# A change to a kernel

A Trainium2 kernel in raw Bass. Each change is traced through the code before it is run; then its result is given, and at the end why.

## The inputs

The reference program's inputs, by name, type and shape:

~~~text
L0_attn_hidden_states: float32 [4, 2048, 256]
L0_attn_Wq: float32 [256, 256]
L0_attn_bq: float32 [256]
L0_attn_Wk: float32 [256, 256]
L0_attn_bk: float32 [256]
L0_attn_Wv: float32 [256, 256]
L0_attn_bv: float32 [256]
L0_attn_Wproj: float32 [16, 256]
L0_attn_log_bandwidth: float32 [16]
L0_ffn_gate_w: float32 [256, 64]
L0_ffn_shared_gate_w: float32 [256, 1]
L0_ffn_shared_gate_up_w: float32 [256, 1024]
L0_ffn_shared_down_w: float32 [512, 256]
L0_ffn_expert_gate_up_w: float32 [64, 256, 256]
L0_ffn_expert_down_w: float32 [64, 128, 256]
~~~

## The kernel

This version passes the check below. Parts that the changes do not touch are left out, as marked.

~~~python
import itertools
import concourse.bass as bass
from concourse import mybir
from contextlib import ExitStack
fp32 = mybir.dt.float32
u32 = mybir.dt.uint32
i32 = mybir.dt.int32
ALU = mybir.AluOpType
ACT = mybir.ActivationFunctionType
AX = mybir.AxisListType
NB, NT, C, H, D = 4, 2048, 256, 16, 16
KB = NT // 128
NE, CAP, TOPK = 64, 128, 8
NI, NS = 128, 512
TOK = NB * NT
NTILE = TOK // 128
NZB = 5
NTB = 10
VW = KB * C + 16
SLOTS = 256
WEIGHTS = {"fst": 10, "fn": 7, "xT": 7, "v": 7, "z": 8, "zT": 3, "cst": 10, "cn": 7, "xst": 10, "hn": 7, "hT": 7, "lg": 4,
           "rm": 15, "re": 8, "sc": 14, "sm": 5, "sg": 4, "gu": 7, "dn": 4, "S": 2}
PARTS = {"S": 1, "xT": 1, "hT": 1, "mT": 1, "zT": 1, "v": 2, "z": 32, "lg": 4, "gu": 2, "dn": 2}
LAG = 3
PLACES = [
# ... lines 26 to 42 left out
def plan():
    return [filled(q, s, s.count("c")) for q, s in enumerate(PLACES)]
# ... lines 45 to 60 left out
def entries():
    o = []
    for q, (kbs, own, slots) in enumerate(plan()):
        for kind, kb, j in slots:
            if kind in ("a", "b"):
                o += [(q, kind, kb, j), (q, kind, kb, j + 1)]
            else:
                o += [(q, "c", kb, j), (q, "m", kb, j)]
    return o
def view(a, offset, dims):
    return bass.AP(a.tensor, a.offset + offset, [list(a.ap[0])] + [list(d) for d in dims])
def rows_at(blk):
    return 13 + 10 * blk
def rest_at(blk):
    return 51 + 49 * blk
def front_at(f, blk):
    return 7 + 100 * (f - 1) + 9 * blk
def z_at(f, tt):
    return front_at(f, 3) + 21 + 11 * tt // 4
def timetable(b):
# ... lines 81 to 84 left out
    if b:
        p = b - 1
        for k in range(4):
# ... lines 88 to 98 left out
            for m in range(4):
                g = r + 19 + 6 * m
                pe += [(g + 3 * up + c, ("gu", p, k, m, up), c) for up in range(2) for c in range(2)]
                ac += [(g + 7, "gu", p, k, m)]
                dv += [(g + 8, "gu", p, k, m)]
            for i in range(4):
                pe += [(r + 46 + 2 * i + h, ("dn", p, k, i), h) for h in range(2)]
                dv += [(r + 51 + 2 * i, "dn", p, k, i)]
    for f in range(1, NB if b == 0 else 0):
        for k in range(4):
            r = front_at(f, k)
# ... lines 110 to 113 left out
            for i in range(2):
                pe += [(r + 13 + 3 * i + t, ("v", f, k, i), t) for t in range(2)]
                dv += [(r + 18 + 3 * i, "v", f, k, i)]
                sy += [(r + 19 + 3 * i, "vs", f, k, i)]
        if f < NB - 1:
            for tt in range(16):
                pe += [(z_at(f, tt) + 2 * c, ("z", f), 2 * tt + c) for c in range(2)]
# ... lines 121 to 125 left out
    if b == 1:
        f = NB - 1
        for h in range(32):
            pe += [(8 + 11 * h // 8, ("z", f), h)]
# ... lines 130 to 132 left out
        sy += [(61, "zq", f)]
    if b == NB - 1:
        sy += [(206 + 2 * k, "a", b, k) for k in range(2)]
    if b + 1 < NB:
        sy += [(212 + 4 * kb + (22 if kb > 7 else 0), "vl", b + 1, kb) for kb in range(KB)]
    for n in range(NZB, NB * H):
        if (n - NZB) // H == b:
            s = 64 * ((n - NZB) % H // 4) + (57, 58, 62, 63)[(n - NZB) % 4]
# ... lines 141 to 145 left out
def bank_uses():
    use, fills = {}, [0] * 8
    def take(unit, k):
        use[unit] = (k, fills[k])
        fills[k] += 1
    ring = 0
# ... lines 152 to 159 left out
    ring = 0
    for b in range(NB):
        for e in timetable(b)[0]:
            if e[2:] in ((), (0,)):
# ... lines 164 to 182 left out
def fused_units():
    return [("M", p, hh, cc, j) for p in range(2) for hh in range(2) for cc in range(2) for j in range(4)]
def front0_order():
    m = fused_units()
    x = [[("xT", 0, k, 0), ("xT", 0, k, 1)] for k in range(4)]
    o = m[0:16] + x[0] + m[16:24] + x[1] + m[24:32] + x[2] + x[3]
    return o + [("bias",), ("z", 0), ("v", 0, 0, 0), ("v", 0, 0, 1), ("zT", 0)] + [("v", 0, k, i) for k in range(1, 4) for i in range(2)]
def gate_units(b, k):
    return [("gu", b, k, m, up) for m in range(4) for up in range(2)]
def tail_first():
    b = NB - 1
    hT = [[(("hT", b, k, c), 4 + c) for c in range(2)] for k in range(4)]
    lg = [(("lg", b, k), (6, 7, 3, 6)[k]) for k in range(4)]
    mT = [(("mT", b, k), (7, 4, 5, 6)[k]) for k in range(4)]
    gate = [(("gu", b, 0, m, 0), (7, 4, 5, 6)[m]) for m in range(4)]
    up = [(("gu", b, 0, m, 1), m) for m in range(4)]
    o = hT[0] + [lg[0], up[0]] + hT[1] + [up[1]] + hT[2] + [lg[1]] + hT[3] + [mT[0], lg[2], mT[1], lg[3], up[2], mT[2], up[3]]
    return o + [mT[3]] + gate
def tail_middle():
    b = NB - 1
    return [(("pv",), 7), (("fs", 0, 0), 5), (("dn", b, 0, 0), 4), (("fs", 0, 1), 6), (("dn", b, 0, 1), 3), (("dn", b, 0, 2), 2),
            (("dn", b, 0, 3), 1)]
def tail_shared():
    b = NB - 1
    o = []
    for k in range(1, 4):
        o += gate_units(b, k) + [("dn", b, k, i) for i in range(4)]
    return o
def shared_in_step(n):
    o = tail_shared()
    return [u for i, u in enumerate(o) if 1 + 60 * i // len(o) == n]
def slots_in_step(n):
    return [(g, i) for g in range(1, 8) for i in range(2) if n == (3 * i if g == 1 else 8 * g - 10 + 4 * i)]
def hits_in_step(n):
    return [(c, i) for c in range(1, 4) for i in range(2) if n == 16 * c - 14 + 4 * i]
def tail_order():
    o = []
    for n in range(-1, NE + 1):
        o += shared_in_step(n) + [("fs", g, i) for g, i in slots_in_step(n)]
    return o
class Pace:
    def __init__(self, entries):
        self.entries, self.at = entries, 0
    def due(self, slot):
        o = []
        while self.at < len(self.entries) and self.entries[self.at][0] <= slot:
            o.append(self.entries[self.at][1:])
            self.at += 1
        return o
class Count:
    def __init__(self):
        self.n = 0
    def up(self, k=1):
        self.n += k
        return self.n
def build(nc, x, Wq, bq, Wk, bk, WvT, bv, WpT, lbw, gates_w, sgu_w, sdn_w, egu_w, edn_w, out):
    with ExitStack() as ctx:
        pe, act, dve, pool, sp = nc.tensor, nc.scalar, nc.vector, nc.gpsimd, nc.sync
        def sb(name, shape, dt=fp32):
            return ctx.enter_context(nc.sbuf_tensor(name, shape, dt))
        def dram(name, shape):
            return nc.dram_tensor(name, shape, fp32, kind="Internal").ap()
        def sem(name):
            return ctx.enter_context(nc.semaphore(name))
        ZQ = dram("zq_rows", (NB, H, H, 128))
        VD = dram("v_rows", (TOK, C))
        MD = dram("fused_w", (16, 128, 1024))
        XH = dram("h_rows", (TOK + 128, C + NE))
        X1 = dram("x1_rows", (TOK, C))
        Y = [dram(f"y_rows{i}", (TOK + 128, C)) for i in range(2)]
        CUM = dram("cum_rows", (NE, NTILE, 128))
        TB = sb("TB", [128, 9 * NT])
        ZB = sb("ZB", [128, 6 * NT])
        V = sb("V", [128, VW])
        ctxn = sb("ctxn", [128, KB, C])
        scr = sb("scr", [128, 4608])
        XF = sb("XF", [128, 2, NT])
# ... lines 260 to 275 left out
        qb = sb("qb", [128, 2])
        nzk = [sb(f"nzk{i}", [128, C]) for i in range(NB)]
        mhalf = sb("mhalf", [128, 4])
        ebase = sb("ebase", [128, 1])
        st6 = [sb(f"st6{i}", [128, 4, 6]) for i in range(5)]
        mv = [sb(f"mv{i}", [128, 4, 2]) for i in range(5)]
        nrs = [sb(f"nrs{i}", [128, 4]) for i in range(4)]
        mrs = sb("mrs", [128, 16 * (NB - 1)])
        nb = [sb(f"nb{i}", [128, 4]) for i in range(4)]
        ve = [sb(f"ve{i}", [128, 4]) for i in range(5)]
# ... lines 286 to 291 left out
        ps = [ctx.enter_context(nc.psum_tensor(f"ps{i}", [128, 512], fp32)) for i in range(8)]
        full = [sem(f"full{k}") for k in range(8)]
        empty = [sem(f"empty{k}") for k in range(8)]
        use, _ = bank_uses()
        quads, E = plan(), entries()
        begin = [[e[0] for e in E].index(q) for q in range(4 * NB)] + [len(E)]
        first_of, first_abs, first_clamp, last_of = {}, {}, {}, {}
        for e, (q, kind, kb, j) in enumerate(E):
# ... lines 300 to 325 left out
        s_xs = sem("s_xs")
# ... lines 327 to 332 left out
        q_cum = [sem(f"q_cum{i}") for i in range(4)]
# ... lines 334 to 348 left out
        BD = view(Z0, 0, [[128, 16], [1, 128]])
        BDsum = view(Z0, 2048, [[1, 128]])
        wqk = [view(Z0, 4096 + 512 * p, [[C, 2], [1, C]]) for p in range(2)]
        def fused_of(tt):
            return view(T0, 1024 * tt, [[512, 2], [1, 512]])
        def fused_piece(unit):
            _, p, hh, cc, j = unit
            return view(T0, 512 * cc + 256 * p + 128 * hh + 32 * j, [[1024, 16], [1, 32]])
        def mbuf(t):
            return view(S0, 1024 * (t % 3), [[512, 2], [1, 512]])
        def mpiece(h):
            return view(S0, 2048 + 512 * (h % 3), [[1, 512]])
        def piece_loads(h):
            return sum(t % 3 == h % 3 for t in range(32)) + h // 3 + 1
        def x_in(b, k):
            if b == 0:
                return view(ctxn[:, 0, 0:1], 1024 * k, [[512, 2], [256, 2], [1, 256]])
            return view(X0, 512 * k, [[NT, 2], [256, 2], [1, 256]])
        def xT_of(b, k):
            return XF[:, :, 512 * k:512 * k + 512]
        def logits(b, k):
            return view(S0, 260 * k if b == last else 3392, [[NE + 1, 4], [1, NE + 1]])
        def rows4(a):
            return [a[:, i, :] for i in range(4)]
        def x_rows(b, k):
            return [x_in(b, k)[:, i // 2, i % 2, :] for i in range(4)]
        last = NB - 1
        def x_of(b, k):
            return view(E0, 1024 * k, [[256, 4], [1, 256]]) if b == last else view(S0, 1024 * (k % 2), [[256, 4], [1, 256]])
        def x1_of(b, k):
            return view(T0, 1024 * k, [[256, 4], [1, 256]]) if b == last else view(S0, 0, [[256, 4], [1, 256]])
        def h_of(b, k):
            return view(T0, 4096 + 1024 * k, [[256, 4], [1, 256]]) if b == last else view(S0, 1024, [[256, 4], [1, 256]])
        def hT_of(b, k):
            return XF[:, :, 512 * k:512 * k + 512] if b == last else view(X0, 1024 * (k % 2), [[512, 2], [1, 512]])
        def before_hT(b, k):
            if b == last:
                return "dn", b - 1, 3, 3
            if k > 1:
                return "gu", b, k - 2, 3, 1
            return ("gu", b - 1, k + 2, 3, 1) if b else ("z", last)
        def act_of(b):
            return view(T0, 4096, [[512, 4], [1, 512]]) if b == last else view(X0, 2048, [[512, 4], [1, 512]])
        def y_rows(b, k):
            if b == last:
                return rows4(view(T0, 1024 * k, [[256, 4], [1, 256]]))
            return [wv_sb[:, 0, :], wv_sb[:, 1, :], view(S0, 3652, [[1, 256]]), view(S0, 3908, [[1, 256]])]
        def y_of(b, k):
            return view(T0, 1024 * k, [[256, 4], [1, 256]])
        def routing(b, k):
            base, o = (T0, 8192 + 1344 * k) if b == last else (S0, 2048)
            b64 = (TB if b == last else scr)[0:NE, 0:1]
            return (view(base, o, [[64, 4], [1, 64]]), view(base, o + 256, [[64, 4], [1, 64]]),
                    view(base, o + 512, [[65, 4], [1, 65]]), view(base, o + 772, [[8, 4], [1, 8]]),
                    view(base, o + 804, [[1, 4]]), view(base, o + 808, [[1, 4]]), view(b64, o + 812, [[1, 512]]))
        def place(e):
            q = E[e][0]
            return 64 * (q % 4) + sum(E[i][1] != "m" for i in range(begin[q], e))
        def negated(q, i):
            return view(H0, 208 * (q % 2) + 64 * i, [[1, 64]])
        def key_column(q, which, i):
            return view(H0, 416 + 36 * (q % 2) + 12 * which + i, [[1, 1]])
        def row_used(o):
            mine = [e for e in range(begin[o // 4], begin[o // 4 + 1]) if E[e][3] == o % 4]
            a = max(e for e in mine if E[e][1] in ("a", "b"))
            m = max(e for e in mine if E[e][1] == "m")
            return [(s_abs, abs_by[a]), (s_bump, bump_by[m])]
        def piece_done(t):
            f, tt = t // 16 + 1, t % 16
            if tt == 15:
                k, m = use["z", f]
                return full[k], m + 1
            return s_zm, 15 * (f - 1) + tt + 1
        def tile_used(e):
            q, _, _, j = E[e]
            if last_of[q, j] == e:
                k, m = use["q", q, j]
                return full[k], m + 1
            return s_used, used_by[e]
        def block_used(b, kb):
            return tile_used(max(e for e in range(begin[4 * b + 3], begin[4 * b + 4]) if E[e][2] == kb))
        def tile(e):
            if e % NTB == 9:
                return ZB[:, 5 * NT:6 * NT]
            return TB[:, (e % NTB) * NT:(e % NTB + 1) * NT]
        def zrow(n):
            return ZB[:, (n % NZB) * NT:(n % NZB + 1) * NT]
        cT4 = [cT[0][:, :], cT[1][:, :], view(wv_sb[:, 0, 0:1], 0, [[1, 512]]), held[:, :]]
        CS = view(ctxn[:, 0, 0:1], 0, [[128, 32], [1, 128]])
# ... lines 438 to 447 left out
        GC = view(E0, 3008, [[128, 4], [1, 128]])
        t2_ = view(E0, 3520, [[128, 4], [1, 128]])
        order = [32 * (g % 2) + 8 * (g // 2) + i for g in range(8) for i in range(8)]
        NX = 6
        AHEAD = NX - 2
        wplace = [view(S0, 1040 + 768 * i, [[1, 768]]) for i in range(4)] + [view(T0, 14720 + 768 * i, [[1, 768]]) for i in range(2)]
        wplace += [view(T0, 6144 + 768 * i, [[1, 768]]) for i in range(2)] + [view(T0, 8192 + 768 * i, [[1, 768]]) for i in range(6)]
        NW = len(wplace)
# ... lines 456 to 462 left out
        WX = 8192
# ... lines 464 to 473 left out
        def chain_of(n):
            return n % 2
        def added_before(n):
            return sum(chain_of(i) == chain_of(n) for i in range(n))
        NF = 5
        NG = NTILE // 4
        NX1 = 9
        NY = 10
        AHEAD_Y = 8
# ... lines 483 to 488 left out
        def sync_program():
# ... lines 490 to 517 left out
            sync_tail()
        def sync_stage(what, b, k=0, i=0):
            if what == "zb":
                n, src_b, g = b, b // H, b % H
# ... lines 522 to 567 left out
            elif what == "a":
                if b == last:
                    for w in row_used(NB * H - 5):
                        sp.wait_ge(*w)
                elif k > 1:
# ... lines 573 to 583 left out
            elif what == "xl":
# ... lines 585 to 589 left out
                sp.dma_start(x1_of(b, k), X1v[4 * b + k]).then_inc(q_xl, 16)
            elif what == "x1":
                sp.wait_ge(s_xs, 4 * b + k + 1)
                sp.dma_start(X1v[4 * b + k], x1_of(b, k) if b == last else x_of(b, k)).then_inc(q_x1[k], 16)
            elif what == "h":
                sp.wait_ge(s_h, 4 * b + k + 1)
                sp.dma_start(XHv[4 * b + k][:, :, 0:C], h_of(b, k)).then_inc(q_h[k], 16)
            elif what == "cum":
                kk, m = use["mT", b, k]
                sp.wait_ge(empty[kk], m + 1)
                sp.dma_start(CUM[:, 16 * b + 4 * k:16 * b + 4 * k + 4, :].rearrange("e i t -> e (i t)"),
                             routing(b, k)[6]).then_inc(q_cum[k], 16)
            elif what == "w2":
                sp.wait_ge(s_wn, 4 * b + k + 1)
                sp.dma_start(XHv[4 * b + k][:, :, C:C + NE], routing(b, k)[0]).then_inc(q_w2[k], 16)
            elif what == "y":
                kk, m = use["dn", b, k, 3]
                sp.wait_ge(empty[kk], m + 1)
                for i in range(2):
                    src = view(y_rows(b, k)[2 * i], 0, [[256, 2], [1, 256]])
                    sp.dma_start(Yv[0][4 * b + k][:, 2 * i:2 * i + 2, :], src).then_inc(q_y, 16)
        def sync_expert(n):
            s = n % NW
            if n >= NW:
                k, m = use["ed", n - NW]
                sp.wait_ge(full[k], m + 1)
            sp.dma_start(wgu[s], egu_w[order[n]].rearrange("(k p) f -> p k f", p=128)).then_inc(q_ew[s], 16)
            sp.dma_start(wdn[s], edn_w[order[n]]).then_inc(q_ew[s], 16)
        def sync_x1(n, done):
            if n == 8:
                for i in range(4):
                    sp.dma_start(x1s[n][i], X1v[n][:, i, :]).then_inc(done, 16)
            else:
                r = x1s[n][0]
                sp.dma_start(view(r, 0, [[256, 4], [1, 256]]), X1v[n]).then_inc(done, 16)
        def sync_cum(h, i, j):
            sp.dma_start(CS[64 * h + i:64 * h + j],
                         CUM[32 * h:32 * h + 32, i:j].rearrange("e i t -> i e t")).then_inc(q_cs, 16)
        def sync_tail():
            b = last
            sp.wait_ge(*tile_used(len(E) - 1))
            for k in range(2, 4):
                sp.dma_start(x_of(b, k), xT_v[b, k]).then_inc(q_a[k], 16)
            sp.wait_ge(q_y, 384)
            for k in range(4):
                sp.wait_ge(q_h[k], 48)
                sp.wait_ge(q_w2[k], 48)
                sp.wait_ge(q_cum[k], 48)
            for n in range(6):
                sync_expert(n)
            sync_stage("x1", b, 0)
            sync_stage("h", b, 0)
            sync_stage("x1", b, 1)
            sync_stage("h", b, 1)
            sync_stage("x1", b, 2)
            sync_stage("x1", b, 3)
            for h in range(2):
                sync_cum(h, 0, 48)
            sync_stage("h", b, 2)
            sync_stage("h", b, 3)
            for k in range(4):
                sync_stage("cum", b, k)
            for k in range(3):
                sp.wait_ge(q_cum[k], 64)
            for h in range(2):
                sync_cum(h, 48, 60)
            sp.wait_ge(q_cum[3], 64)
            for h in range(2):
                sync_cum(h, 60, 64)
            for k in range(4):
                sync_stage("w2", b, k)
            for k in range(4):
                sp.wait_ge(q_x1[k], 64)
                sp.wait_ge(q_h[k], 64)
                for c in range(2):
                    kk, mm = use["hT", b, k, c]
                    sp.wait_ge(full[kk], mm + 1)
            for n in range(6, 8):
                sync_expert(n)
            for k in range(4):
                sp.wait_ge(q_w2[k], 64)
            for n in range(8, NW):
                sync_expert(n)
            for o in range(NB * H - 4, NB * H):
                for w in row_used(o):
                    sp.wait_ge(*w)
            for n in range(NW, NE):
                sync_expert(n)
                if n % 4 == 2 and n // 4 - 4 in range(NX1):
                    sync_x1(n // 4 - 4, q_px)
            sp.wait_ge(s_idx, 16)
            for n in range(NX1, NG):
                k, m = use["ed", 48 + 2 * (n - NX1)]
                sp.wait_ge(full[k], m + 1)
                sync_x1(n, q_px)
            k, m = use["dn", b, 3, 3]
            sp.wait_ge(full[k], m + 1)
            for c in range(2):
# ... lines 688 to 703 left out
        def sync_load(n, c):
            if n >= NY and c == 0:
                sp.wait_ge(q_o[n - NY], 16)
            sp.dma_start(yt[n % NY][c], Yv[c][n]).then_inc(q_f[n % NY], 16)
        def whole(out_, w, moving, start, stop):
            return pe.matmul(out_, w, moving, start=start, stop=stop)
        def columns4(out_, w, moving, start, stop):
            for c in range(4):
                r = slice(32 * c, 32 * c + 32)
                ins = pe.matmul(out_[r, :], w[:, r], moving, start=start, stop=stop)
            return ins
        def flip(unit, src4, c):
            k, m = use[unit]
            for i in range(4):
                ins = pe.transpose(ps[k][:, 128 * i:128 * i + 128], src4[i][:, 128 * c:128 * c + 128], ident[:, :])
            ins.then_inc(full[k], 1)
        def tensor_stage(unit, part=None):
            for p in range(PARTS[unit[0]]) if part is None else (part,):
                tensor_part(unit, p)
# ... lines 723 to 817 left out
        def tensor_quad_out(q, t):
            kk, mm = use["q", q, t]
            k, m = use["qt", q, t]
            pe.wait_ge(empty[kk], mm + 1)
            if m:
                pe.wait_ge(empty[k], m)
            for i in range(4):
                ins = pe.transpose(ps[k][:, 128 * i:128 * i + 128], (cT4[t] if q == 15 else cT[t % 2])[:, 128 * i:128 * i + 128],
                                   ident[:, :])
            ins.then_inc(full[k], 1)
        def tensor_fused(unit):
            k, m = use[unit]
            _, p, hh, cc, j = unit
            if m:
                pe.wait_ge(empty[k], m)
            pe.wait_ge(q_w, 224)
            r = slice(32 * j, 32 * j + 32)
            pe.matmul(ps[k][:, :], wqk[p][r, hh, 128 * cc:128 * cc + 128], BD[r, :, 32 * j:32 * j + 32],
                      start=True, stop=True).then_inc(full[k], 1)
        def tensor_bias():
            k, m = use["bias",]
            pe.wait_ge(empty[k], m)
            pe.wait_ge(s_bds, 1)
            for hh in range(2):
                pe.matmul(ps[k][:, hh:hh + 1], BDsum, bqc[:, hh:hh + 1], start=True, stop=True)
                ins = pe.matmul(ps[k][:, 128 + 128 * hh:256 + 128 * hh], view(bkc[:, hh:hh + 1], 0, [[0, 128]]), BDsum,
                                start=True, stop=True)
            ins.then_inc(full[k], 1)
# ... lines 846 to 859 left out
        def tensor_program():
            for unit in front0_order():
# ... lines 862 to 865 left out
                else:
                    tensor_stage(unit)
            upper = [min(e for e in range(begin[4 * b], begin[4 * b + 4]) if E[e][2] >= 8) for b in range(NB)]
            for b in range(NB):
                pace = Pace(timetable(b)[0])
                if b == 0:
# ... lines 872 to 893 left out
        def tensor_slots(g, i):
            h, c = g % 2, g // 2
            rows_ = slice(64 * h, 64 * h + 64)
            k, m = use["fs", g, i]
            k7, m7 = use["pk", g, i]
            pe.wait_ge(s_hit, 2 * c + i + 1)
            pe.wait_ge(empty[k], m)
            pe.wait_ge(empty[k7], m7)
            pe.wait_ge(s_pick, 1)
            e0 = 32 * h + 8 * c + 4 * i
            for j in range(4):
                e_ = 8 * c + 4 * i + j
                a = pe.matmul(ps[k][:, 128 * j:128 * j + 128], hit[rows_, e_, :], CS[rows_, e_, :], start=True, stop=True)
                d = pe.matmul(ps[7][:, 2 * (e0 + j):2 * (e0 + j) + 2], hit[rows_, e_, :], pick[rows_, :], start=True, stop=True)
            a.then_inc(full[k], 1)
            d.then_inc(full[7], 1)
        def tensor_tail():
            k, m = use["q", 15, 0]
            pe.wait_ge(empty[k], m + 1)
            for i in range(17):
                pe.matmul(ps[k][:, :], ident[:, :], wsgu[:, 0, 0:512], start=True, stop=True)
            for unit, _ in tail_first():
                tensor_stage(unit)
            k, m = use["pv",]
            pe.wait_ge(empty[k], m)
            pe.wait_ge(s_shift, 1)
            pe.wait_ge(q_cs, 96)
            pe.matmul(ps[7][:, 0:32], shift, CS[:, :, 127], start=True, stop=True).then_inc(full[7], 1)
            tensor_slots(0, 0)
            tensor_stage(("dn", last, 0, 0))
            tensor_slots(0, 1)
            for i in range(1, 4):
                tensor_stage(("dn", last, 0, i))
            for n in range(-1, NE + 1):
                if n + 1 < NE:
                    e = n + 1
                    k, m = use["et", e]
                    pe.wait_ge(empty[k], m)
                    pe.wait_ge(q_xe[e % NX], 16 * (e // NX + 1))
                    for c in range(2):
                        ins = pe.transpose(ps[k][:, 128 * c:128 * c + 128], xe[e % NX][:, 128 * c:128 * c + 128], ident[:, :])
                    ins.then_inc(full[k], 1)
                if 0 <= n < NE:
                    k, m = use["eg", n]
                    kk, mm = use["et", n]
                    pe.wait_ge(empty[k], m)
                    pe.wait_ge(empty[kk], mm + 1)
# ... lines 941 to 969 left out
        def scalar_stage(what, b, k=0, m=0):
            if what in ("xT", "hT"):
                bank, u = use[what, b, k, 1]
                act.wait_ge(full[bank], u + 1)
                if what == "hT":
                    kk, mm = use[before_hT(b, k)]
                    act.wait_ge(full[kk], mm + 1)
                dst = (xT_of if what == "xT" else hT_of)(b, k)
                act.activation(dst[:, 1, :], ps[bank][:, :], ACT.Copy).then_inc(empty[bank], 1)
            elif what == "qc":
                bank, u = use["q", 15, k]
                act.wait_ge(full[bank], u + 1)
                if k < 2:
                    kk, mm = use["qt", 14, 2 + k]
                    act.wait_ge(full[kk], mm + 1)
                elif k == 2:
                    act.wait_ge(q_y, 384)
                act.activation(cT4[k], ps[bank][:, :], ACT.Copy).then_inc(empty[bank], 1)
            elif what in ("cn", "hn"):
                act.wait_ge(s_crs if what == "cn" else s_xrs, 4 * b + k + 1)
                src = rows4(ctxn[:, 4 * k:4 * k + 4, :] if what == "cn" else x1_of(b, k))
                dst = src if what == "cn" else rows4(h_of(b, k))
                for i in range(4):
                    ins = act.activation(dst[i], src[i], ACT.Identity, bias=nb[k][:, i:i + 1], scale=rs[k][:, i:i + 1])
                ins.then_inc(s_cn if what == "cn" else s_h, 1)
            elif what == "hT2":
                kk, mm = use[before_hT(b, k)]
                act.wait_ge(full[kk], mm + 1)
                for c in range(2):
                    bank, u = use["hT", b, k, c]
                    act.wait_ge(full[bank], u + 1)
                    act.activation(hT_of(b, k)[:, c, :], ps[bank][:, :], ACT.Copy).then_inc(empty[bank], 1)
            elif what == "ex":
                act.wait_ge(s_e, 4 * b + k + 1)
                E4 = routing(b, k)[2]
                act.activation(E4, E4, ACT.Exp).then_inc(s_ex, 1)
            elif what == "gu":
                bank, u = use["gu", b, k, m, 0]
                act.wait_ge(full[bank], u + 1)
                if k and m == 0:
                    kk, mm = use["dn", b, k - 1, 3]
                    act.wait_ge(full[kk], mm + 1)
                elif m == 0 and b != last:
                    kk, mm = use[("dn", b - 1, 3, 3) if b else ("z", last)]
                    act.wait_ge(full[kk], mm + 1)
                elif m == 0:
                    for i in range(2):
                        act.wait_ge(q_h[i], 64)
                        for c in range(2):
                            kk, mm = use["hT", b, i, c]
                            act.wait_ge(full[kk], mm + 1)
                act.activation(act_of(b)[:, m, :], ps[bank][:, :], ACT.Silu).then_inc(empty[bank], 1)
        def scalar_program():
# ... lines 1023 to 1037 left out
            for unit in front0_order():
                if unit[0] == "xT" and unit[3]:
                    scalar_stage("xT", 0, unit[2])
                elif unit[0] == "M" and unit[4] != 3:
                    k, m = use[unit]
                    act.wait_ge(full[k], m + 1)
                    act.activation(fused_piece(unit), view(ps[k][:, 0:1], 0, [[32, 16], [1, 32]]), ACT.Copy).then_inc(empty[k], 1)
            for b in range(NB):
                pace = Pace(timetable(b)[2])
                act.wait_ge(s_nz, b + 1)
# ... lines 1048 to 1051 left out
                    for w in pace.due(place(e) - 1):
                        scalar_stage(*w)
                    if kind not in ("a", "b"):
                        continue
                    if first_abs[q, j] == e:
                        act.wait_ge(q_zb[head % NZB], 16 * (head // NZB + 1))
                    if e >= NTB:
                        act.wait_ge(*tile_used(e - NTB))
                    elif e < 8:
                        act.wait_ge(q_ms[e // 2], 16)
                    act.activation(tile(e), zrow(head), ACT.Abs, bias=nzk[b][:, kb * H + g:kb * H + g + 1],
                                   scale=1.0).then_inc(s_abs, 1)
                for w in pace.due(SLOTS + 64):
                    scalar_stage(*w)
            scalar_tail()
        def scalar_tail():
            b = last
            for k in range(4):
                scalar_stage("qc", b, k)
            for k in range(3):
                scalar_stage("cn", b, k)
            scalar_stage("hn", b, 0)
            scalar_stage("hT2", b, 0)
            scalar_stage("cn", b, 3)
            scalar_stage("hn", b, 1)
            scalar_stage("hn", b, 2)
            scalar_stage("hT2", b, 1)
            scalar_stage("hn", b, 3)
            scalar_stage("hT2", b, 2)
            scalar_stage("hT2", b, 3)
            for k in range(4):
                scalar_stage("ex", b, k)
            for m in range(4):
                scalar_stage("gu", b, 0, m)
            for n in range(-1, NE + 1):
                if 0 <= n < NE:
                    k, m = use["eg", n]
                    act.wait_ge(full[k], m + 1)
                    if n >= 2:
                        kk, mm = use["ed", n - 2]
                        act.wait_ge(full[kk], mm + 1)
                    act.activation(ae[n % 2], ps[k][:, 0:128], ACT.Silu).then_inc(s_es, 1)
                if n > 0:
                    e = n - 1
                    k, m = use["ed", e]
                    act.wait_ge(full[k], m + 1)
                    if e >= NX:
                        act.wait_ge(q_sc[chain_of(e - NX)], 16 * (added_before(e - NX) + 1))
                    act.activation(ye[e % NX], ps[k][:, 0:256], ACT.Copy,
                                   scale=xe[e % NX][:, C + order[e]:C + order[e] + 1]).then_inc(empty[k], 1)
                if n >= 0:
                    for unit in shared_in_step(n - 1):
                        if unit[0] == "gu" and unit[4] == 0:
                            scalar_stage("gu", b, unit[2], unit[3])
            for n in range(NG):
                act.wait_ge(s_nm, n + 1)
                for i in range(4):
                    k, m = use["ys", n, i // 2]
                    ins = act.activation(yt[n % NY][0][:, i, :], ps[k][:, 256 * (i % 2):256 * (i % 2) + 256], ACT.Identity,
                                         bias=nm[n][:, i:i + 1], scale=rs[n % NF][:, i:i + 1])
                    if i % 2:
                        ins.then_inc(empty[k], 1)
        def vector_stats(s, src4, done, v, half=None):
            rows = (0, 1, 2, 3) if half is None else (2 * half, 2 * half + 1)
            for i in rows:
                ins = dve.bn_stats(st6[s][:, i, :], src4[i])
            ins.then_inc(s_v, 1)
            v.up()
            if half is None:
                vector_moments(s, done, v)
        def vector_moments(s, done, v):
            dve.wait_ge(s_v, v.n)
            for i in range(4):
                ins = dve.bn_aggr(mv[s][:, i, :], st6[s][:, i, :])
            ins.then_inc(done, 1)
        def vector_norm(s, dst4, src4, done, half):
            for i in (2 * half, 2 * half + 1):
                ins = dve.tensor_scalar(dst4[i], src4[i], mv[s][:, i, 0:1], rs[s][:, i:i + 1],
                                        ALU.subtract, ALU.mult)
            if half:
                ins.then_inc(done, 1)
        def vector_both(v, what, b, k):
            vector_stage(v, what, b, k, 0)
            vector_stage(v, what, b, k, 1)
            if what in ("fst", "cst", "xst"):
                vector_stage(v, what, b, k, 2)
        def vector_stage(v, what, b, k=0, i=0):
            if what == "S":
                bank, u = use["S", b]
# ... lines 1141 to 1190 left out
            elif what == "cn":
# ... lines 1192 to 1196 left out
                if i:
                    ins.then_inc(s_xs, 1)
            elif what == "xs":
                if k == 0:
                    dve.wait_ge(*tile_used(len(E) - 1))
                dve.wait_ge(s_cn, k + 1)
                dve.wait_ge(q_a[k], 16 * (b + 1))
                dve.tensor_tensor(x1_of(b, k), x_of(b, k), ctxn[:, 4 * k:4 * k + 4, :], ALU.subtract).then_inc(s_xs, 1)
            elif what == "xst":
                if b == last:
                    dve.wait_ge(s_xs, 4 * b + k + 1)
                else:
                    dve.wait_ge(q_xl, 16 * (4 * b + k + 1))
# ... lines 1210 to 1225 left out
            elif what == "lg":
# ... lines 1227 to 1230 left out
                if b == k == 0:
                    dve.wait_ge(q_zq, 32 * NB)
                    for j in range(2):
                        dve.wait_ge(q_vs[j], 16 * 4 * last)
                dve.tensor_copy(logits(b, k),
                                view(ps[bank][:, 0:1], 0, [[65, 4], [1, 65]])).then_inc(empty[bank], 1)
            elif what == "rm":
# ... lines 1238 to 1240 left out
                if b != last and (b or k):
                    dve.wait_ge(q_w2[(k - 1) % 4], 16 * (b + (k > 0)))
                    dve.wait_ge(q_cum[(k - 1) % 4], 16 * (b + (k > 0)))
                for t in range(4):
                    ins = dve.max(mx[:, t, :], logits(b, k)[:, t, 0:NE])
# ... lines 1246 to 1304 left out
        def vector_quad_copy(q, t):
            bank, u = use["q", q, t]
            dve.wait_ge(full[bank], u + 1)
            if q or t > 1:
                k, m = use["qt", q if t > 1 else q - 1, (t - 2) % 4]
                dve.wait_ge(full[k], m + 1)
            dve.tensor_copy(cT[t % 2][:, :], ps[bank][:, :]).then_inc(empty[bank], 1)
        def vector_quad_scale(q, t):
            bank, u = use["qt", q, t]
            b = q // 4
            dve.wait_ge(full[bank], u + 1)
            if b and q % 4 == 0 and t == 0:
                dve.wait_ge(s_xs, 4 * b)
            dve.tensor_tensor(view(ctxn[:, 0, 0:1], 64 * (q % 4) + 16 * t, [[C, 4], [4 * C, 4], [1, 16]]),
                              view(ps[bank][:, 0:1], 0, [[128, 4], [32, 4], [1, 16]]),
                              view(Sq[q % 2][:, 0:1], 16 * t, [[0, 4], [0, 4], [1, 16]]), ALU.subtract).then_inc(empty[bank], 1)
        def vector_program():
# ... lines 1322 to 1344 left out
            for unit in front0_order():
# ... lines 1346 to 1366 left out
                elif unit[0] == "v":
                    vector_stage(v, *unit)
            for b in range(NB):
                pace = Pace(timetable(b)[1])
                dve.wait_ge(s_nz, b + 1)
                for n in range(begin[4 * b], begin[4 * b + 4]):
# ... lines 1373 to 1380 left out
                    for e in pace.due(place(n)):
                        vector_stage(v, *e)
                    if kind in ("c", "m"):
                        vector_clamp(n)
                    elif kind == "a" or n % 2:
                        T = tile(n) if kind == "a" else view(tile(n - 1), 0, [[1, 2 * NT]])
                        dve.wait_ge(s_abs, abs_by[n])
                        dve.tensor_scalar(T, T, 1.0, 1.0, ALU.min, ALU.subtract).then_inc(s_bump, 1)
                for e in pace.due(SLOTS + 64):
                    vector_stage(v, *e)
            vector_tail(v)
        def vector_clamp(e):
# ... lines 1393 to 1404 left out
            dve.tensor_scalar(tile(e), zrow(head), key_column(q, low, i), key_column(q, low + 1, i),
                              ALU.max, ALU.min).then_inc(s_bump, 1)
        def vector_hits(c, i, v):
            sl = slice(8 * c + 4 * i, 8 * c + 4 * i + 4)
            s4 = view(iof, 0, [[0, 4], [1, 128]])
            end = view(CS[:, sl, 127:128], 0, [[128, 4], [0, 128]])
            dve.tensor_tensor(hit[:, sl, :], s4, view(prev_c, 8 * c + 4 * i, [[1, 4], [0, 128]]), ALU.is_ge)
            dve.wait_ge(s_hit, 2 * c + i)
            dve.tensor_tensor(t2_, s4, end, ALU.is_lt).then_inc(s_v, 1)
            dve.wait_ge(s_v, v.up())
            dve.tensor_tensor(hit[:, sl, :], hit[:, sl, :], t2_, ALU.mult).then_inc(s_hit, 1)
        def vector_slots(g, i, v):
            h, c = g % 2, g // 2
            k, m = use["fs", g, i]
            k7, m7 = use["pk", g, i]
            e0 = 32 * h + 8 * c + 4 * i
            sl = slice(e0, e0 + 4)
            dve.wait_ge(full[k7], m7 + 1)
            dve.tensor_scalar(tf[:, sl], view(ps[7][:, 0:1], 2 * e0 + 1, [[2, 4]]), nsc, sc8, ALU.mult, ALU.add).then_inc(s_v, 1)
            dve.wait_ge(s_v, v.up())
            dve.tensor_tensor(ta[:, sl], view(ps[7][:, 0:1], 2 * e0, [[2, 4]]), tf[:, sl], ALU.add).then_inc(empty[7], 1)
            dve.wait_ge(full[k], m + 1)
            dve.tensor_scalar(GC, view(ps[k][:, 0:1], 0, [[128, 4], [1, 128]]), scol[:, 0:1], None, ALU.is_le).then_inc(empty[k], 1)
            dve.wait_ge(empty[k], m + 1)
            dve.tensor_reduce(off[:, sl], GC, AX.X, ALU.add).then_inc(s_v, 1)
            dve.wait_ge(s_v, v.up())
            dve.tensor_tensor(tf[:, sl], off[:, sl], ta[:, sl], ALU.add).then_inc(s_v, 1)
            dve.wait_ge(s_v, v.up())
            dve.tensor_copy(idx2[:, sl], tf[:, sl]).then_inc(s_idx, 1)
        def vector_gates(v):
            dve.wait_ge(s_ex, 4 * NB)
            dve.tensor_scalar(sg[:, 0:16], view(routing(last, 0)[2][:, 0, 64:65], 0, [[1344, 4], [65, 4]]), 1.0, None,
                              ALU.add).then_inc(s_v, 1)
            dve.wait_ge(s_v, v.up())
            dve.reciprocal(sg[:, 0:16], sg[:, 0:16]).then_inc(s_v, 1)
            v.up()
        def vector_tail(v):
# ... lines 1442 to 1444 left out
            for k in range(3):
                vector_both(v, "cst", b, k)
            vector_stage(v, "xs", b, 0)
            vector_both(v, "xst", b, 0)
            vector_both(v, "cst", b, 3)
            for k in range(1, 4):
                vector_stage(v, "xs", b, k)
                vector_both(v, "xst", b, k)
            for h in range(2):
                dve.tensor_scalar(pick[64 * h:64 * h + 64, 0:1], scol[64 * h:64 * h + 64, :], 128.0,
                                  -8064.0 - 8192.0 * h, ALU.mult, ALU.add)
            dve.memset(pick[:, 1:2], 1.0)
            dve.tensor_scalar(nsc, scol[:, 0:1], -1.0, None, ALU.mult)
            dve.tensor_scalar(sc8, scol[:, 0:1], 8064.0, None, ALU.add).then_inc(s_pick, 1)
            for k in range(4):
                vector_stage(v, "lg", b, k)
                vector_stage(v, "rm", b, k)
                vector_stage(v, "re", b, k)
                if k == 1:
                    vector_stage(v, "sc", b, 0)
            for k in range(1, 4):
                vector_stage(v, "sc", b, k)
            for k in range(3):
                vector_stage(v, "sm", b, k)
            vector_gates(v)
            vector_stage(v, "sm", b, 3)
            for m in range(3):
                vector_stage(v, "gu", b, 0, m)
            k, m = use["pv",]
            dve.wait_ge(full[k], m + 1)
            dve.tensor_copy(prev_c, ps[7][:, 0:32]).then_inc(empty[7], 1)
            dve.wait_ge(empty[7], m + 1)
            dve.wait_ge(s_pick, 1)
            dve.wait_ge(s_iota, 1)
            vector_hits(0, 0, v)
            vector_stage(v, "gu", b, 0, 3)
            vector_hits(0, 1, v)
            for i in range(2):
                vector_slots(0, i, v)
            for i in range(4):
                vector_stage(v, "dn", b, 0, i)
            for n in range(-1, NE + 1):
                if n + 1 < NE:
                    e = n + 1
                    k, m = use["et", e]
                    dve.wait_ge(full[k], m + 1)
                    if e >= 2:
                        kk, mm = use["eg", e - 2]
                        dve.wait_ge(full[kk], mm + 1)
                    dve.tensor_copy(xeT[e % 2], view(ps[k][:, 0:1], 0, [[128, 2], [1, 128]])).then_inc(empty[k], 1)
                if 0 <= n < NE:
                    k, m = use["eg", n]
                    dve.wait_ge(s_es, n + 1)
                    dve.tensor_tensor(ae[n % 2], ae[n % 2], ps[k][:, 128:256], ALU.mult).then_inc(empty[k], 1)
                for c, i in hits_in_step(n):
                    vector_hits(c, i, v)
                for unit in shared_in_step(n - 1):
                    if unit[0] == "dn":
                        vector_stage(v, "dn", b, unit[2], unit[3])
                    elif unit[4]:
                        vector_stage(v, "gu", b, unit[2], unit[3])
                for g, i in slots_in_step(n - 1):
                    vector_slots(g, i, v)
# ... lines 1508 to 1527 left out
        def vector_sums(n, v):
            for h in range(2):
                k, m = use["ys", n, h]
                dve.wait_ge(full[k], m + 1)
            vector_stats(n % NF, [ps[use["ys", n, i // 2][0]][:, 256 * (i % 2):256 * (i % 2) + 256] for i in range(4)], s_omv, v)
        def pool_rstd(s, moments, n, done, p, eps=1e-5):
            pool.wait_ge(moments, n)
            pool.tensor_scalar(ve[s][:, :], view(mv[s][:, 0, 1:2], 0, [[2, 4]]), eps, None, ALU.add).then_inc(s_p, 1)
            pool.wait_ge(s_p, p.up())
            pool.tensor_tensor(rs[s][:, :], ve[s][:, :], mhalf[:, 0:4], ALU.pow).then_inc(done, 1)
        def pool_affine(s, moments, n, done, p, eps=1e-5):
            pool.wait_ge(moments, n)
            pool.tensor_scalar(nb[s][:, :], view(mv[s][:, 0, 0:1], 0, [[2, 4]]), -1.0, None, ALU.mult)
            pool.tensor_scalar(ve[s][:, :], view(mv[s][:, 0, 1:2], 0, [[2, 4]]), eps, None, ALU.add).then_inc(s_p, 1)
            pool.wait_ge(s_p, p.up())
            pool.tensor_tensor(rs[s][:, :], ve[s][:, :], mhalf[:, 0:4], ALU.pow).then_inc(s_p, 1)
            pool.wait_ge(s_p, p.up())
            pool.tensor_tensor(nb[s][:, :], nb[s][:, :], rs[s][:, :], ALU.mult).then_inc(done, 1)
        def pool_minus(s, n, p, eps):
            pool.wait_ge(s_cmv, n + 1)
            pool.tensor_scalar(ve[s][:, :], view(mv[s][:, 0, 1:2], 0, [[2, 4]]), eps, None, ALU.add).then_inc(s_p, 1)
            pool.wait_ge(s_p, p.up())
            pool.tensor_tensor(rs[s][:, :], ve[s][:, :], mhalf[:, 0:4], ALU.pow).then_inc(s_p, 1)
            pool.wait_ge(s_p, p.up())
            pool.tensor_tensor(mrs[:, 4 * n:4 * n + 4], view(mv[s][:, 0, 0:1], 0, [[2, 4]]), rs[s][:, :], ALU.mult)
            pool.tensor_scalar(nrs[s][:, :], rs[s][:, :], -1.0, None, ALU.mult).then_inc(s_crs, 1)
        def pool_route(b, k):
            R4, M4, E4, mx, sm, sg4, cm = routing(b, k)
            if b != last:
                pool.wait_ge(s_e, 4 * b + k + 1)
                pool.tensor_tensor(E4[:, :, 64:65], view(ebase[:, 0:1], 0, [[0, 4], [0, 1]]), E4[:, :, 64:65],
                                   ALU.pow).then_inc(s_eg, 1)
                pool.tensor_tensor(E4[:, :, 0:64], view(ebase[:, 0:1], 0, [[0, 4], [0, 64]]), E4[:, :, 0:64],
                                   ALU.pow).then_inc(s_ex, 1)
            pool.wait_ge(s_ex, 4 * b + k + 1)
            pool.tensor_tensor(R4, E4[:, :, 0:64], M4, ALU.mult).then_inc(s_w0, 1)
        def pool_weights(b, k):
            R4, M4, E4, mx, sm, sg4, cm = routing(b, k)
            pool.wait_ge(s_sm, 4 * b + k + 1)
            pool.tensor_tensor(R4, R4, view(sm, 0, [[1, 4], [0, 64]]), ALU.mult).then_inc(s_wn, 1)
        def pool_program():
# ... lines 1569 to 1585 left out
            pool_keys(1)
            for b in range(NB):
                if b:
                    for k in range(4):
# ... lines 1590 to 1600 left out
                else:
                    for n in range(4, 4 * NB):
                        pool_rstd(n % 4, s_fmv, n + 1, s_frs, p)
                        if n % 4 == 3:
# ... lines 1605 to 1609 left out
            pool_affine(3, s_cmv, 4 * b + 4, s_crs, p, 1e-5 * NT * NT)
            for k in range(1, 4):
                pool_affine(k, s_xmv, 4 * b + k + 1, s_xrs, p)
            pool.wait_ge(s_xs, 4 * NB)
            pool.iota(ioi, pattern=[[1, 128]], base=0, channel_multiplier=0).then_inc(s_p, 1)
            pool.wait_ge(s_p, p.up())
            pool.tensor_copy(iof, ioi).then_inc(s_iota, 1)
            pool.memset(shift, 0.0).then_inc(s_p, 1)
            pool.wait_ge(s_p, p.up())
            pool.affine_select(out=shift, in_=shift, compare_op=ALU.not_equal, fill=1.0, base=1,
                               pattern=[[-1, 128]], channel_multiplier=1).then_inc(s_p, 1)
            pool.wait_ge(s_p, p.up())
            pool.memset(shift[:, 64:65], 0.0).then_inc(s_shift, 1)
            for k in range(4):
                pool_route(b, k)
                pool_weights(b, k)
            for k in range(4):
                pool.wait_ge(q_h[k], 64)
                pool.wait_ge(q_w2[k], 64)
                pool.wait_ge(q_cum[k], 64)
            pool.wait_ge(q_zero, 48)
            for n in range(AHEAD):
                pool_gather(n)
            for n in range(-1, NE + 1):
                if 0 <= n and n + AHEAD < NE:
                    pool_gather(n + AHEAD)
                if n > 1:
                    pool_add(n - 2)
            pool_add(NE - 1)
            for n in range(NG):
                s = n % NF
# ... lines 1641 to 1653 left out
        def pool_keys(q):
            if q == 4 * NB:
                return
            b, own = q // 4, quads[q][0]
# ... lines 1658 to 1675 left out
        def pool_gather(n):
            s = n % NX
            pool.wait_ge(s_idx, 2 * (n // 8) + 1 + n % 8 // 4)
            if n >= NX:
                k, m = use["ed", n - NX]
                pool.wait_ge(empty[k], m + 1)
            pool.indirect_dma_start(xe[s], None, XH, bass.IndirectOffsetOnAxis(
                ap=idx2[:, order[n]:order[n] + 1].bitcast(u32), axis=0)).then_inc(q_xe[s], 16)
# ... lines 1684 to 1702 left out
_A = 'L0_attn_'
_F = 'L0_ffn_'
def kernel(**inputs):
# ... lines 1706 to 1723 left out
    for n, a in lay.items():
        a = _np.ascontiguousarray(a)
        arrays["in_" + n] = a
        args.append(nc.dram_tensor("in_" + n, a.shape, _mybir.dt.from_np(a.dtype), kind="ExternalInput").ap())
    out = nc.dram_tensor("out_0", (4, 2048, 256), _mybir.dt.float32, kind="ExternalOutput").ap()
# ... lines 1729 to 1732 left out
~~~

## The check

Each version is built for the chip and then run in the instruction-level simulator with its race detector on. The run must end, and the outputs must be finite and agree with the reference within bounds. A version can fail by a data race, a semaphore race, a deadlock, NaN or inf, wrong values, a read of memory that it has not written, or a refusal by the build. The simulator fills memory that was never written with NaN and refuses most reads of bytes that still belong to an earlier tile.

## Change 1, to the kernel above

~~~diff
--- before.py
+++ after.py
@@ -200,8 +200,7 @@
     return o + [mT[3]] + gate
 def tail_middle():
     b = NB - 1
-    return [(("pv",), 7), (("fs", 0, 0), 5), (("dn", b, 0, 0), 4), (("fs", 0, 1), 6), (("dn", b, 0, 1), 3), (("dn", b, 0, 2), 2),
-            (("dn", b, 0, 3), 1)]
+    return [(("pv",), 7), (("fs", 0, 0), 5), (("fs", 0, 1), 6), (("dn", b, 0, 0), 4), (("dn", b, 0, 1), 3)]
 def tail_shared():
     b = NB - 1
     o = []
@@ -209,6 +208,8 @@
         o += gate_units(b, k) + [("dn", b, k, i) for i in range(4)]
     return o
 def shared_in_step(n):
+    if n == -1:
+        return [("dn", NB - 1, 0, i) for i in (2, 3)]
     o = tail_shared()
     return [u for i, u in enumerate(o) if 1 + 60 * i // len(o) == n]
 def slots_in_step(n):
@@ -622,8 +623,8 @@
             else:
                 r = x1s[n][0]
                 sp.dma_start(view(r, 0, [[256, 4], [1, 256]]), X1v[n]).then_inc(done, 16)
-        def sync_cum(h, i, j):
-            sp.dma_start(CS[64 * h + i:64 * h + j],
+        def sync_cum(eng, h, i, j):
+            eng.dma_start(CS[64 * h + i:64 * h + j],
                          CUM[32 * h:32 * h + 32, i:j].rearrange("e i t -> i e t")).then_inc(q_cs, 16)
         def sync_tail():
             b = last
@@ -637,27 +638,17 @@
                 sp.wait_ge(q_cum[k], 48)
             for n in range(6):
                 sync_expert(n)
-            sync_stage("x1", b, 0)
             sync_stage("h", b, 0)
-            sync_stage("x1", b, 1)
+            sp.wait_ge(s_xs, 4 * NB)
+            for h in range(2):
+                sync_cum(sp, h, 0, 48)
             sync_stage("h", b, 1)
-            sync_stage("x1", b, 2)
-            sync_stage("x1", b, 3)
-            for h in range(2):
-                sync_cum(h, 0, 48)
             sync_stage("h", b, 2)
             sync_stage("h", b, 3)
             for k in range(4):
-                sync_stage("cum", b, k)
-            for k in range(3):
-                sp.wait_ge(q_cum[k], 64)
-            for h in range(2):
-                sync_cum(h, 48, 60)
-            sp.wait_ge(q_cum[3], 64)
-            for h in range(2):
-                sync_cum(h, 60, 64)
+                sync_stage("w2", b, k)
             for k in range(4):
-                sync_stage("w2", b, k)
+                sync_stage("x1", b, k)
             for k in range(4):
                 sp.wait_ge(q_x1[k], 64)
                 sp.wait_ge(q_h[k], 64)
@@ -668,6 +659,7 @@
                 sync_expert(n)
             for k in range(4):
                 sp.wait_ge(q_w2[k], 64)
+                sp.wait_ge(q_cum[k], 64)
             for n in range(8, NW):
                 sync_expert(n)
             for o in range(NB * H - 4, NB * H):
@@ -920,9 +912,8 @@
             pe.wait_ge(q_cs, 96)
             pe.matmul(ps[7][:, 0:32], shift, CS[:, :, 127], start=True, stop=True).then_inc(full[7], 1)
             tensor_slots(0, 0)
-            tensor_stage(("dn", last, 0, 0))
             tensor_slots(0, 1)
-            for i in range(1, 4):
+            for i in range(2):
                 tensor_stage(("dn", last, 0, i))
             for n in range(-1, NE + 1):
                 if n + 1 < NE:
@@ -1064,6 +1055,12 @@
                 for w in pace.due(SLOTS + 64):
                     scalar_stage(*w)
             scalar_tail()
+        def scalar_counts(k):
+            kk, m = use["mT", last, k]
+            act.wait_ge(empty[kk], m + 1)
+            act.wait_ge(s_xs, 4 * NB)
+            act.dma_start(CUM[:, 16 * last + 4 * k:16 * last + 4 * k + 4, :].rearrange("e i t -> e (i t)"),
+                          routing(last, k)[6]).then_inc(q_cum[k], 16)
         def scalar_tail():
             b = last
             for k in range(4):
@@ -1079,8 +1076,20 @@
             scalar_stage("hn", b, 3)
             scalar_stage("hT2", b, 2)
             scalar_stage("hT2", b, 3)
-            for k in range(4):
-                scalar_stage("ex", b, k)
+            scalar_stage("ex", b, 0)
+            scalar_stage("ex", b, 1)
+            scalar_counts(0)
+            scalar_stage("ex", b, 2)
+            scalar_stage("ex", b, 3)
+            for k in range(1, 4):
+                scalar_counts(k)
+            for k in range(3):
+                act.wait_ge(q_cum[k], 64)
+            for h in range(2):
+                sync_cum(act, h, 48, 60)
+            act.wait_ge(q_cum[3], 64)
+            for h in range(2):
+                sync_cum(act, h, 60, 64)
             for m in range(4):
                 scalar_stage("gu", b, 0, m)
             for n in range(-1, NE + 1):
@@ -1468,7 +1477,7 @@
                 vector_stage(v, "sm", b, k)
             vector_gates(v)
             vector_stage(v, "sm", b, 3)
-            for m in range(3):
+            for m in range(4):
                 vector_stage(v, "gu", b, 0, m)
             k, m = use["pv",]
             dve.wait_ge(full[k], m + 1)
@@ -1476,12 +1485,11 @@
             dve.wait_ge(empty[7], m + 1)
             dve.wait_ge(s_pick, 1)
             dve.wait_ge(s_iota, 1)
-            vector_hits(0, 0, v)
-            vector_stage(v, "gu", b, 0, 3)
-            vector_hits(0, 1, v)
+            for i in range(2):
+                vector_hits(0, i, v)
             for i in range(2):
                 vector_slots(0, i, v)
-            for i in range(4):
+            for i in range(2):
                 vector_stage(v, "dn", b, 0, i)
             for n in range(-1, NE + 1):
                 if n + 1 < NE:
@@ -1622,6 +1630,7 @@
             pool.memset(shift[:, 64:65], 0.0).then_inc(s_shift, 1)
             for k in range(4):
                 pool_route(b, k)
+            for k in range(4):
                 pool_weights(b, k)
             for k in range(4):
                 pool.wait_ge(q_h[k], 64)
~~~

### Trace

1. Hunks in order.
   - `tail_middle`: order becomes pv, fs00, fs01, dn0, dn1; banks 7, 5, 6, 4, 3.
   - `shared_in_step(-1)`: returns dn 2 and dn 3 of slice 0.
   - `sync_cum`: takes an engine.
   - `sync_tail`: h0, a wait on `s_xs`, CS tiles 0..48, h1..h3, w2, then x1. The cum stores leave SP, and a `q_cum` 64 wait goes before expert 8.
   - `tensor_tail`: two slot units, then dn 0 and 1.
   - `scalar_counts` and `scalar_tail`: ACT now stores CUM and loads CS 48..64.
   - `vector_tail`: gu 3 moves before the hits; dn 0..1 stay.
   - `pool_program`: four routes, then four weights.

2. Banks. Could the new order stop PE? pv on bank 7 follows gate 0, which ACT's Silu empties. fs00 (5) and fs01 (6) follow gates 2 and 3, also emptied by ACT. dn0 (4) follows gate 1. dn1 (3) follows up 3, emptied by DVE at gu 3, which now precedes the hits. No bank in this list is shared, so swapping dn0 and fs01 does not alter a fill number between them.

3. Does PE's second slot unit wait on DVE work that itself waits on it? PE needs `s_hit` 2, and DVE runs both hits without needing a slot result: hit (0,1) waits only `s_hit` 1 and DVE's own `s_v`. If bank 7 must be emptied between pk00 and pk01, `vector_slots(0, 0)` does so with `.then_inc(empty[7], 1)`, needing only full pk00 and fs00. No cycle forms.

4. dn 2 and 3. DVE visits `shared_in_step(n - 1)`, so it handles them at n=0, after et(1) and eg(0). ACT's `if n >= 0` branch sees them at n=0 and skips them by `unit[0] == "gu"`. Steps 1, 2, 4 and 6 of the old list hold one unit each; step 6 also carries fs(2,0), so two ring units in one step already occurred. The ring's banks and PE's call are in the omitted lines of `bank_uses` and `tensor_tail`; nothing is concluded from them. The next Silu into `act_of` is gu(1,0), visited by ACT at n=2, and it waits `use["dn", b, k - 1, 3]`, full of dn 3. That closes its overwrite.

5. CS shares all of `ctxn`: 32*128 = 4096 = 16*256 floats. Who reads `ctxn` last? The four xs subtractions, each raising `s_xs`; 16 is the total. SP waits 16 before `sync_cum(sp, h, 0, 48)`, and ACT waits 16 in `scalar_counts`. `q_cs` gets 2+2+2 DMAs, 96, which is what PE waits for. Only that total is awaited, so two issuing queues do no harm there.

6. CUM data. Tiles 0..47 are batches 0..2, whose stores SP awaited at 48. Tiles 48..60 are k=0..2 of the last batch and 60..64 are k=3; ACT waits 64 on the corresponding `q_cum` before each load. The Trainium skill's DMA page says queue order does not order DMAs and the full completion count does, and these waits supply it for the data.

7. ACT as issuer: does it block what it needs? `counts(0)` follows ex(1) and needs sc0. DVE runs lg1, rm1, re1, sc0; mT0 on PE comes after hT3, whose bank is freed by ACT's hT2(2), already done. ex(2) and ex(3) need re 2 and 3, which follow sc0. counts 1..3 need sc1..3, after all exps. No cycle is visible.

8. Pool. route(3) waits `s_ex` 16 from ACT; sm0..3 wait on Pool's route results, not on weights by any printed line. Each k has its own routing block of 1344 floats at T0 8192. weights(k) waits `s_sm`. This works.

9. x1 stores come later now. They read T0 1024k, which the dn results later overwrite. Whether DVE's dn stage waits `q_x1` is in omitted lines; if it does, SP reaches x1 after w2, which needs only `s_wn` 16, earlier than dn on DVE. Experts 6..7 still follow `q_x1`, `q_h` and the hT waits. Experts 8..13 overwrite routing blocks; the added `sp.wait_ge(q_cum[k], 64)` covers the cm read that ACT now issues.

10. `q_cum` now has two issuers: SP for batches 0..2 (16 each, reaching 48) and ACT for the last. SP still waits `sp.wait_ge(q_cum[k], 48)` near the top of `sync_tail`. Previously SP waited 48 and only then issued the fourth store. Is ACT's fourth store ordered after the third store or after that wait?

11. For k=0..2: DVE's `rm` at b=2 waits `q_cum[(k - 1) % 4]` at 16*(2+1) = 48 for k=1, 2 and 3. That covers `q_cum[0]`, `[1]` and `[2]`, and ACT's counts follow DVE's later work. So 48 is already there when ACT adds.

12. For k=3: rm at b=2, k=0 waits `q_cum[3]` only at 32. The wait at 48 would belong to rm(3,0), but `if b != last` skips it. ACT's waits before counts(3) are empty of mT3, `s_xs` 16, and earlier stages. `s_xs` depends on `q_a`, whose k=2,3 loads SP issues before the 48 waits. Nothing SP does after those waits (expert loads, h stores) feeds ACT before its gu stage, which comes after counts.

13. So `q_cum[3]` >= 48 can be met in form by increments of the third SP store mixed with those of ACT's store, while SP then loads experts over scr, the third store's source. The DMA page gives this case: two DMAs in flight on one semaphore let a wait pass before the first has fully landed. `qc` 2 on ACT waits `q_y` 384, whose DMAs are other SP stores; that count is not `q_cum`. An unseen wait in `sync_stage` or `vector_tail` could close this, but no printed line does.

14. Weighing: bank order, CS reuse, routing reuse and ACT's place close on printed lines. The one opening is the ACT increment of `q_cum[3]`, unordered with SP's 48 wait. In time the third store probably lands long before, so the values would probably be right; the detector would likely object to the ordering. The forecast is a semaphore race, with a pass still quite possible if omitted waits order the two.

Verdict before the run: it fails with a semaphore race (chance of passing: 45 in 100).

### Result

The version passed the check.

## Why change 1 passed

A near version failed with a data race:

~~~text
RaceCondition: Single-core race (core 0)
WRITE(TB) without proper synchronization with prior op READ(TB) that updates q_cum0 to 64, but this WRITE only waited on q_cum0 >= 48. Both are SDMA packets (numbered per (queue, engine) ring, over the whole run, in the order their producers registered them): prior is packets on HWDGE queue of Activation (qActDynamicHW) engines 0,1,2,3,4,5,6,7,8,9,10,11,12,13,14,15 (#10 on engine 0); current is packets on HWDGE queue of SP (qSPDynamicHW) engines 0,1,2,3,4,5,6,7,8,9,10,11,12,13,14,15 (#408 on engine 0): different DMA queues, and nothing but a waited semaphore orders packets across queues. Remed [cut]
[cut]
~~~

From that version to this one:

~~~diff
--- before.py
+++ after.py
@@ -660,4 +660,5 @@
             for k in range(4):
                 sp.wait_ge(q_w2[k], 64)
+                sp.wait_ge(q_cum[k], 64)
             for n in range(8, NW):
                 sync_expert(n)
~~~

The easiest place to break is the last batch's counts in TB. `routing(last, k)` puts them at `o + 812`, so k=0 holds T0 columns 9004 to 9516 on 64 partitions. `wplace[9]` is T0 8960 to 9728, and slots 10 to 13 reach the counts of k=1 and k=2. The change moves the CUM store, which reads those bytes, from SP to ACT. With it go SP's own `q_cum` waits at 64, which protected the slots in the passing kernel.

The line that keeps it right is the added `sp.wait_ge(q_cum[k], 64)` before `for n in range(8, NW)`. Without it SP had waited only for 48, the first three batches. The message says just that: a write to TB on SP's queue, a prior read on ACT's queue raising `q_cum0` to 64, and a wait of only 48. The pair is likely expert 9's weights against the k=0 store; the message names neither.

The rule comes from the message: only a waited semaphore orders packets across queues. The DMA page agrees that the full completion count is what orders two DMAs on different queues.

Sharing `q_cum` between two issuers also holds. `scalar_counts` waits `s_xs` 16, which needs `q_a[3]` at 64 from a load SP issued after its third CUM stores.

On a chip. No chip run of this version is shown, and a pass in the simulator leaves that open.

The trace in hindsight. Steps 13 and 14 went wrong; what step 12 states is true, but it stops short. Step 12 met the decisive chain, "`s_xs` depends on `q_a`, whose k=2,3 loads SP issues before the 48 waits", and dropped it. It asked only what follows the 48 waits, not what the load's completion says about earlier SP stores.

`sync_program` ends with `sync_tail()`, which calls the cum stage for no earlier batch in its printed lines, so the third CUM stores precede the `x_of(b, k)` loads on SP. The DMA page says a semaphore increment lands only after every earlier write of that SDMA engine. The 64-row CUM store and, likely, the 128-partition load each use 16 engines; the layout of `xT_v` is not printed. `dve.wait_ge(q_a[k], 16 * (b + 1))` is 64 at the last batch, and `act.wait_ge(s_xs, 4 * NB)` carries it to ACT.

Step 13's "no printed line does" is therefore false, and the DMA page's case of two DMAs in flight does not apply. Step 14's forecast of a semaphore race rests on step 13 and falls with it. The passing version has no such fault. Step 9 closed the real risk correctly.

To carry over. When a DMA moves to another issuing queue, recheck every later overwrite of its source for a wait on its new completion count, or on that of a later DMA of its new queue that uses the same SDMA engines, unless the overwrite is a later packet of the same ring as the read. Before calling a shared semaphore unordered, follow waits on later DMAs of the first queue that use the same SDMA engines.
